# A change to a kernel

A Trainium2 kernel in raw Bass. Each change is traced through the code before it is run; then its result is given, and at the end why.

## The inputs

From the reference program:

~~~python
kernel_name = 'mk_decoder_postln_d1_seqx_r8_eb2bc0'
~~~

The reference program's inputs, by name, type and shape:

~~~text
x: float32 [2, 256, 512]
ctx_4096: float32 [2, 512, 512]
L0_attn_w_attn: float32 [512, 1536]
L0_attn_b_attn: float32 [1536]
L0_attn_w_proj: float32 [512, 512]
L0_attn_b_proj: float32 [512]
L0_xattn_Wq: float32 [512, 4096]
L0_xattn_Wk: float32 [512, 1024]
L0_xattn_Wv: float32 [512, 1024]
L0_xattn_Wo: float32 [4096, 512]
L0_xattn_q_norm_w: float32 [128]
L0_xattn_k_norm_w: float32 [128]
L0_ffn_up: float32 [16, 32, 128]
L0_ffn_down: float32 [16, 128, 32]
L0_ffn_perm: int32 [512]
~~~

## The kernel

This version passes the check below. Parts that the changes do not touch are left out, as marked.

~~~python
from contextlib import ExitStack
import concourse.bass as bass
from concourse import mybir
P = 128
ALU = mybir.AluOpType
ACT = mybir.ActivationFunctionType
AX = mybir.AxisListType
F32 = mybir.dt.float32
F32R = mybir.dt.float32r
I32 = mybir.dt.int32
B, S, D = 2, 256, 512
TOK = B * S
TT = TOK // P
# ... lines 14 to 17 left out
SA_HEADS, SA_DIM = 32, 16
SA_SCALE = 1.0 / SA_DIM
SLOPES = [2.0 ** (-(h + 1) / 4) for h in range(SA_HEADS)]
MASKED = -1e36
XH, KVH, HD = 32, 8, 128
GRP = XH // KVH
KEYS = C + S
KTL = KEYS // P
HALF = KEYS // 2
X_SCALE = float(HD) ** -0.5
RMS_EPS = 1e-6
FH, FD, FM = 16, 32, 128
HPT = P // FD
def three_passes(nc, out, a_hi, a_lo, b_hi, b_lo, first, last):
    nc.tensor.matmul(out, a_hi, b_hi, start=first, stop=False)
    nc.tensor.matmul(out, a_hi, b_lo, start=False, stop=False)
# ... lines 34 to 41 left out
    def sem(self, name):
        return self.ctx.enter_context(self.nc.semaphore(name))
HB = SA_HEADS * B
PER_TILE = P // SA_DIM
# ... lines 46 to 49 left out
def order_of_work():
    order = [("S", 0)]
    q, skipped = 0, set()
    for n in range(HB):
        if n + 1 < HB:
            order.append(("S", n + 1))
        if q not in skipped and (q % PARTS == 2 or q % (2 * PARTS) == PARTS + 4):
            skipped.add(q)
# ... lines 58 to 74 left out
    for q in range(q, ROWS * PARTS + 5):
# ... lines 76 to 78 left out
        order += [("Q", j) for j in range(TT) if q == ROWS * PARTS + (-1, 1, 4, 4)[j]]
# ... lines 80 to 87 left out
def self_attention_and_keys(nc, d, k):
    with ExitStack() as ctx:
# ... lines 90 to 99 left out
        v, att = k.q_sq, k.q
# ... lines 101 to 109 left out
        bias = t.sb("alibi", [P, 2, S])
        s_sb = t.sb("s_self", [P, 2, 3 * P])
        pT = t.sb("pT_self", [P, 2, 3 * P])
        mx = t.sb("mx_self", [P, 2, 2])
        nm = t.sb("nm_self", [P, 2, 2])
# ... lines 115 to 123 left out
        k_raw = t.sb("k_raw", [P, KVH, HD])
        k_sq = t.sb("k_sq", [P, KVH // 2, HD])
# ... lines 126 to 128 left out
        k_nrm = t.sb("k_nrm", [P, KVH, HD])
        kT_st = t.sb("kT_st", [P, 2, KVH, P])
        v_st = t.sb("v_st", [P, 2, KVH, HD])
        x, bank, ident = k.x, k.bank, k.ident
# ... lines 133 to 140 left out
        qk_ps, q_out, k_out = t.sem("qk_ps"), t.sem("q_out"), t.sem("k_out")
        v_ps, v_out = t.sem("v_ps"), t.sem("v_out")
        bias_made = t.sem("alibi_made")
        s_ps, s_half, s_out = t.sem("s_ps_self"), t.sem("s_half_self"), t.sem("s_out_self")
        nm_made, p_made = t.sem("nm_made_self"), t.sem("p_made_self")
        pt_ps, pt_out, o_ps = t.sem("pt_ps_self"), t.sem("pt_out_self"), t.sem("o_ps_self")
        rinv_made, att_out = t.sem("rinv_made_self"), t.sem("att_out")
        at_ps, at_hi, at_lo = t.sem("at_ps_self"), t.sem("at_hi_self"), t.sem("at_lo_self")
        y_ps, y_sum, y_stats, y_mv = t.sem("y_ps1"), t.sem("y_sum1"), t.sem("y_stats1"), t.sem("y_mv1")
        var_made, rstd_made, x1_made = t.sem("var_made1"), t.sem("rstd_made1"), t.sem("x1_made")
        x1t_ps, x1t_hi, x1t_lo = t.sem("x1t_ps"), t.sem("x1t_hi"), t.sem("x1t_lo")
        c_in = [t.sem("c_in0"), t.sem("c_in1")]
        ct_ps, ct_hi, ct_lo = t.sem("ct_ps"), t.sem("ct_hi"), t.sem("ct_lo")
        g_ps = t.sem("group_ps")
        kg_out, ksq_made, kss_made, kms_made = t.sem("kg_out"), t.sem("ksq_made"), t.sem("kss_made"), t.sem("kms_made")
# ... lines 156 to 164 stand in the diff
        ORDER = order_of_work()
        pairs = [(h, b) for h in range(SA_HEADS) for b in range(B)]
        GH = KVH // 2
        def tokens(j):
            return slice(j * P, (j + 1) * P)
        def split_of(p, i):
            return (w_hi[:, SLOT[p], i, :], w_lo[:, SLOT[p], i, :]) if p < 7 else (k.wq_hi[:, i, :], k.wq_lo[:, i, :])
        @block.sync
        def _(sp):
            def load_weights(p):
                name, g = (("w_attn", 0), ("w_attn", 1), ("w_attn", 2), ("Wk", 0), ("Wk", 1), ("Wv", 0), ("Wv", 1),
                           ("w_proj", 0), ("Wq", 0))[p]
                for i in range(KT):
                    split = KT * (p - 1) + i + 1
                    if p > 0 and split <= EARLY:
# ... lines 180 to 201 left out
            v_view = k.v_dram.rearrange("h p (n e) -> p h n e", e=HD)
            k_view = k.kT_dram.rearrange("h p (n e) -> p h n e", e=P)
            for n in range(ROWS):
                at = n % 2 * KTL + n // 2
# ... lines 206 to 212 left out
                sp.dma_start(v_view[:, :, at, :], v_st[:, n % 2, :, :]).then_inc(v_store[n % 2], 16)
                sp.wait_ge(kt_out, 2 * n + 2)
                sp.dma_start(k_view[:, :, at, :], kT_st[:, n % 2, :, :]).then_inc(k_store[n % 2], 16)
# ... lines 216 to 220 left out
        def _(pool):
# ... lines 222 to 236 left out
            def alibi(h):
                if h >= 2:
                    pool.wait_ge(s_out, 2 * (h - 1))
                nc.gpsimd.tensor_scalar(bias[:, h % 2, :], rel[:], SLOPES[h] / SA_SCALE, 1.0, ALU.mult, ALU.mult)\
# ... lines 241 to 259 left out
        def _(act):
# ... lines 261 to 267 left out
            def exponentials(n):
                h, b = pairs[n]
                act.wait_ge(nm_made, n + 1)
                for qt, (a, e) in enumerate(((0, P), (P, 3 * P))):
                    nc.scalar.activation(s_sb[:, n % 2, a:e], s_sb[:, n % 2, a:e], ACT.Exp,
                                         bias=nm[:, n % 2, qt:qt + 1], scale=SA_SCALE,
                                         accum_out=rsum[:, 2 * b + qt, h:h + 1]).then_inc(p_made, 1)
            def part(n, r):
                if r in (2, 4):
                    g = r // 2 - 1
                    w = slice(GH * g, GH * (g + 1))
                    if n >= 1:
# ... lines 280 to 282 left out
                        nc.scalar.activation(kT_st[:, (n - 1) % 2, w, :].rearrange("p h e -> p (h e)"),
                                             bank[:, TRANSPOSED, :], ACT.Copy, scale=nw[:]).then_inc(kt_out, 1)
# ... lines 285 to 307 left out
            for m in range(KT):
                act.wait_ge(qk_ps, m + 1)
                nc.scalar.activation(qT[:, m, :], bank[:, 4 + m, :], ACT.Identity, bias=cols[:, m:m + 1])\
# ... lines 311 to 322 left out
            for what, a in ORDER:
                if what == "S":
                    exponentials(a)
# ... lines 326 to 344 left out
                elif what == "Q":
                    act.wait_ge(q_ps, a + 1)
                    nc.scalar.activation(k.q[:, a, :], bank[:, a, :], ACT.Copy).then_inc(q_rows_out, 1)
        @block.vector
        def _(dve):
# ... lines 350 to 355 left out
            nc.vector.tensor_scalar(odd[:], even[:], -1.0, 1.0, ALU.mult, ALU.add).then_inc(mask, 1)
# ... lines 357 to 364 left out
            def softmax_shift(n):
# ... lines 366 to 368 left out
                for qt, (a, e, rel0) in enumerate(((0, P, P), (P, 3 * P, 0))):
                    nc.vector.tensor_tensor_reduce(out=s_sb[:, n % 2, a:e], in0=bank[:, n % 2, a:e],
                                                   in1=bias[:, h % 2, rel0:S], scale=1.0, scalar=-3e38,
                                                   op0=ALU.add, op1=ALU.max,
                                                   accum_out=mx[:, n % 2, qt:qt + 1])\
# ... lines 374 to 376 left out
                nc.vector.tensor_scalar(nm[:, n % 2, :], mx[:, n % 2, :], -SA_SCALE, None, ALU.mult)\
# ... lines 378 to 383 left out
            def take_attention(m):
                w = slice(PER_TILE * m, PER_TILE * (m + 1))
# ... lines 386 to 389 left out
                nc.vector.tensor_tensor(att[:, :, m * P:(m + 1) * P].rearrange("p t (h e) -> p t h e", e=SA_DIM),
                                        bank[:, 4, :].rearrange("p (t h e) -> p t h e", t=TT, e=SA_DIM),
                                        rinv[:, :, w].rearrange("p t (h a) -> p t h a", a=1)
                                        .to_broadcast([P, TT, PER_TILE, SA_DIM]), ALU.mult).then_inc(att_out, 1)
# ... lines 394 to 399 left out
            def part(n, r):
# ... lines 401 to 404 left out
                if r in (3, 5):
                    g = r // 2 - 1
                    dve.wait_ge(ksq_made, 2 * n + g + 1)
                    nc.vector.tensor_reduce(k_ss[:, GH * g:GH * (g + 1)], k_sq[:], AX.X, ALU.add).then_inc(kss_made, 1)
                if r == 5:
                    dve.wait_ge(kss_made, 2 * n + 2)
                    nc.vector.tensor_scalar(k_ms[:], k_ss[:], 1.0 / HD, RMS_EPS, ALU.mult, ALU.add).then_inc(kms_made, 1)
# ... lines 412 to 415 left out
                elif r == 7:
# ... lines 417 to 419 left out
                    nc.vector.tensor_tensor(k_nrm[:], k_raw[:], k_inv[:].rearrange("p (h a) -> p h a", a=1)
                                            .to_broadcast([P, KVH, HD]), ALU.mult).then_inc(knrm_made, 1)
# ... lines 422 to 429 left out
            nc.vector.tensor_tensor(nw[:], cols[:, 2 * KT:2 * KT + 1], cols[:, 2 * KT + 1:2 * KT + 2], ALU.mult)\
# ... lines 431 to 434 left out
            for m in range(KT):
                dve.wait_ge(qk_ps, KT + m + 1)
                for dst, keep in ((kT_even, even), (kT_odd, odd)):
                    nc.vector.tensor_scalar(dst[:, m, :], bank[:, 4 + m, :], cols[:, KT + m:KT + m + 1],
                                            keep[:], ALU.add, ALU.mult).then_inc(k_out, 1)
            context_lo(0)
            for what, a in vector_order(ORDER):
# ... lines 442 to 454 left out
                elif what == "Y":
                    done = LN_ORDER.index(a) + 1
                    dve.wait_ge(y_ps, done)
                    nc.vector.tensor_tensor(x[:, a, :], bank[:, a, :], x[:, a, :], ALU.add).then_inc(y_sum, 1)
                    dve.wait_ge(y_sum, done)
                    nc.vector.bn_stats(stats[:, a, :], x[:, a, :]).then_inc(y_stats, 1)
                    dve.wait_ge(y_stats, done)
                    nc.vector.bn_aggr(mv[:, a, :], stats[:, a, :]).then_inc(y_mv, 1)
                    dve.wait_ge(y_mv, done)
                    nc.vector.tensor_scalar(var[:, a:a + 1], mv[:, a, 1:2], LN_EPS, None, ALU.add).then_inc(var_made, 1)
                elif what == "LN":
                    dve.wait_ge(rstd_made, LN_ORDER.index(a) + 1)
                    nc.vector.tensor_scalar(x[:, a, :], x[:, a, :], mv[:, a, 0:1], rstd[:, a:a + 1],
                                            ALU.subtract, ALU.mult).then_inc(x1_made, 1)
                elif what == "XT":
                    done = LN_ORDER.index(a) + 1
                    dve.wait_ge(x1t_hi, done)
                    nc.vector.tensor_tensor(xT_lo[:, :, tokens(a)], bank[:, a, :].rearrange("p (k t) -> p k t", k=KT),
                                            f32(xT_hi[:, :, tokens(a)]), ALU.subtract).then_inc(x1t_lo, 1)
                elif what == "WQ":
                    for i in range(KT):
# ... lines 476 to 494 stand in the diff
            for j in range(TT):
                pe.wait_ge(x_in[j], 16)
                for i in range(KT):
                    last = nc.tensor.transpose(bank[:, j, tokens(i)], x[:, j, i * P:(i + 1) * P], ident[:])
                last.then_inc(xt_ps, 1)
            pe.wait_ge(xt_lo, TT)
            for m in range(2 * KT):
                if m == 1:
                    pe.wait_ge(bias_in, 64)
                    nc.tensor.transpose(bank[:, 7, 0:2 * KT + 2], col_rows[:], ident[0:2 * KT + 2, 0:2 * KT + 2])\
                        .then_inc(col_ps, 1)
                if m == 3:
                    pe.wait_ge(col_out, 1)
                if m >= KT:
                    pe.wait_ge(q_out, m - KT + 1)
# ... lines 510 to 524 left out
            def scores(n):
                h, b = pairs[n]
                m, r = h // PER_TILE, 32 * (h % PER_TILE // 2)
                keys = kT_odd if h % 2 else kT_even
                if n >= 2:
                    pe.wait_ge(s_out, n - 1)
                nc.tensor.matmul(bank[:, n % 2, 0:P], qT[r:r + 32, m, b * S:b * S + P],
                                 keys[r:r + 32, m, b * S:b * S + P], start=True, stop=True)
                nc.tensor.matmul(bank[:, n % 2, P:3 * P], qT[r:r + 32, m, b * S + P:b * S + S],
                                 keys[r:r + 32, m, b * S:b * S + S], start=True, stop=True).then_inc(s_ps, 1)
# ... lines 535 to 541 left out
            def weigh_values(n):
                h, b = pairs[n]
                w = slice(h * SA_DIM, (h + 1) * SA_DIM)
# ... lines 545 to 547 left out
                for qt, kt, start, stop in ((0, 0, True, True), (1, 0, True, False), (1, 1, False, True)):
                    at = (2 * b + qt) * P + h % PER_TILE * SA_DIM
                    last = nc.tensor.matmul(bank[:, 4, at:at + SA_DIM], pT[:, n % 2, tokens(qt + kt)],
# ... lines 551 to 599 left out
            for what, a in ORDER:
                if what == "S":
                    scores(a)
# ... lines 603 to 626 left out
                        last = nc.tensor.transpose(bank[:, a, tokens(i)], x[:, a, i * P:(i + 1) * P], ident[:])
                    last.then_inc(x1t_ps, 1)
                elif what == "Q":
                    if a == 0:
                        pe.wait_ge(x1t_lo, TT)
                        pe.wait_ge(wq_los, KT)
                    for i in range(KT):
                        last = three_passes(nc, bank[:, a, :], xT_hi[:, i, tokens(a)], xT_lo[:, i, tokens(a)],
                                            k.wq_hi[:, i, :], k.wq_lo[:, i, :], i == 0, i == KT - 1)
                    last.then_inc(q_ps, 1)
UNITS = 2 * B
UT = 4
TILES = UNITS * UT
PIECE = 4
RING = 3
FILLERS = ((("W", 2), ("QT", 2), ("QT", 3), ("W", 3)),
# ... lines 643 to 648 stand in the diff
    def __init__(self, i, first=False, more=True, ahead=True):
        self.i, self.first, self.more, self.ahead = i, first, more, ahead
        begin, shift = (self.BEFORE, 0) if first else (self.BEFORE - 2 + self.EACH * i, self.BEFORE - 2)
        shift = self.BEFORE if first else shift
        self.use, self.bank = {}, {}
        n = 0
        for s in range(UNITS):
            for what, a in self.tensor_order(s):
                if what in ("T", "Q", "QT", "W"):
                    self.use[s, what, a] = begin + n
                    self.bank[s, what, a] = 4 + (shift + n) % RING
                    n += 1
        self.end = begin + n
# ... lines 662 to 668 stand in the diff
        return kept
    def scored(self, s):
        return self.more or s < UNITS - 1
    def tensor_order(self, s):
        f = self.fillers(s)
        order = [("T", 0), ("S", 0), ("T", 1), f[0], f[1], ("T", 2), ("O", 0), ("S", 1), ("T", 3), ("O", 1),
                 ("S", 2), ("T", 4), ("O", 2), ("S", 3), ("T", 5), ("O", 3), f[2], f[3], ("O", 4), ("O", 5)]
        return [e for e in order if e is not None and (e[0] != "S" or self.scored(s))]
    def scalar_order(self, s):
        f = self.fillers(s)
        order = [("T", 0), ("T", 1), ("E", 0), f[0], f[1], ("T", 2), ("T", 3), ("E", 1), ("T", 4), ("E", 2),
                 ("T", 5), ("E", 3), f[2], f[3], ("O", 0)]
        return [e for e in order if e is not None and (e[0] != "E" or self.scored(s))]
    def vector_order(self, s):
        f = self.fillers(s)
# ... lines 684 to 687 left out
def cross_attention(nc, d, k):
    with ExitStack() as ctx:
# ... lines 690 to 697 left out
        wo_raw = t.sb("wo_raw", [P, GRP, D])
        wo_hi = t.sb("wo_hi", [P, GRP, D], F32R)
        wo_lo = t.sb("wo_lo", [P, GRP, D], F32R)
        q, q_sq, q_ss, q_ms, q_inv, q_rms, minus_half = k.q, k.q_sq, k.q_ss, k.q_ms, k.q_inv, k.q_rms, k.minus_half
        qT_hi = t.sb("qT_hi", [P, GRP, TOK], F32R)
        qT_lo = t.sb("qT_lo", [P, GRP, TOK], F32R)
        prob = t.sb("prob", [P, 2 * UT, KEYS])
        mx = t.sb("x_mx", [P, 2 * UT])
        nm = t.sb("x_nm", [P, 2 * UT])
        rsum = t.sb("x_rsum", [P, 2 * UT])
        rinv = t.sb("x_rinv", [P, 2 * UT])
        pT_hi = t.sb("pT_hi", [P, KTL, UT * P], F32R)
        pT_lo = t.sb("pT_lo", [P, KTL, UT * P], F32R)
        oT_hi = t.sb("oT_hi", [P, GRP, TOK], F32R)
        oT_lo = t.sb("oT_lo", [P, GRP, TOK], F32R)
        x, bank, ident = k.x, k.bank, k.ident
        k_in = k.k_in
        v_in = [t.sem("xv_in0"), t.sem("xv_in1")]
        wq_in, wo_in = t.sem("wq_in"), t.sem("wo_in")
        piece_hi = t.sem("piece_hi")
        k_split, v_split, wq_split, wo_split = t.sem("xk_split"), t.sem("xv_split"), t.sem("wq_split"), t.sem("wo_split")
        ring_full = t.sem("ring_full")
# ... lines 720 to 725 stand in the diff
        s_full, mx_made, nm_made = t.sem("s_full"), t.sem("x_mx_made"), t.sem("x_nm_made")
        exp_made, rinv_made, prob_made = t.sem("exp_made"), t.sem("x_rinv_made"), t.sem("prob_made")
        pt_his = t.sem("pt_his")
        o_full, o_his, o_out = t.sem("o_full"), t.sem("o_his"), t.sem("o_out")
        x_stats, x_mv, var_made, rstd_made, x2_made = (t.sem("x_stats"), t.sem("x_mv"), t.sem("x_var"), t.sem("x_rstd"),
                                                       t.sem("x2_made"))
        perm_in, index_made, perm_made, matrix_made = (t.sem("perm_in"), t.sem("index_made"), t.sem("perm_made"),
                                                       t.sem("matrix_made"))
        perm_row_i, perm_row, index_row = wq_raw[:, 0, :].bitcast(I32), wq_raw[:, 1, :], wq_raw[:, 2, :]
        perm_cols_i, perm_cols = wq_raw[:, 3, 0:KT].bitcast(I32), wq_raw[:, 3, KT:2 * KT]
        index_col = wq_raw[:, 3, 2 * KT:3 * KT]
        block = ctx.enter_context(nc.Block())
        def turns(eng, body):
            body(Turn(0, first=True))
            with eng.Fori(1, KVH - 2) as i:
                body(Turn(i))
            body(Turn(KVH - 2, ahead=False))
            body(Turn(KVH - 1, more=False, ahead=False))
        def first_bank(use):
            return 4 + use % RING
        last_use = Turn(KVH - 1, more=False, ahead=False).end
# ... lines 747 to 749 left out
        def column(u, j):
            g, tt = tile_of(u, j)
            return slice(tt * GRP + g, tt * GRP + g + 1)
        def columns(b):
            return slice(2 * b * GRP, 2 * (b + 1) * GRP)
        @block.sync
        def _(sp):
            wq_view = d["Wq"].rearrange("(k p) (h n) -> h p k n", p=P, n=D)
            wo_view = d["Wo"].rearrange("(h g p) n -> h p g n", p=HD, g=GRP)
# ... lines 759 to 804 left out
        def _(pool):
            awaited = pool.alloc_register("awaited")
            def wait_alone(sem, value):
                if not isinstance(value, int):
                    pool.reg_mov(awaited, value)
                    value = awaited
                pool.wait_ge(begun, 1)
                pool.wait_ge(sem, value)
            def split(hi, lo, raw, count, done):
                nc.gpsimd.tensor_scalar(hi, raw, 1.0, 1.0, ALU.mult, ALU.mult).then_inc(piece_hi, 1)
                pool.wait_ge(piece_hi, count + 1)
                nc.gpsimd.tensor_tensor(lo, raw, f32(hi), ALU.subtract).then_inc(done, 1)
            def keys(b, piece, i, count):
                w = slice(piece * HALF, (piece + 1) * HALF)
                wait_alone(k_in[b], 16 * i + 16)
                split(k_hi[:, b, w], k_lo[:, b, w], k_raw[b][:, w], count, k_split)
            def values(b, piece, i, count):
                w = slice(piece * HALF, (piece + 1) * HALF)
                wait_alone(v_in[b], 16 * i + 16)
                split(v_hi[:, b, w], v_lo[:, b, w], v_raw[:, b, w], count, v_split)
            def query_weights(piece, i, count):
                wait_alone(wq_in, 16 * i)
                split(wq_hi[:, piece, :], wq_lo[:, piece, :], wq_raw[:, piece, :], count, wq_split)
            def output_weights(piece, i, count):
                wait_alone(wo_in, 16 * i + 16)
                split(wo_hi[:, piece, :], wo_lo[:, piece, :], wo_raw[:, piece, :], count, wo_split)
            def inverse_rms(b, i):
                pool.wait_ge(ms_made, 2 * i + b - 1)
                nc.gpsimd.tensor_tensor(q_inv[:, columns(b)], q_ms[:, columns(b)], minus_half[:, columns(b)], ALU.pow)\
                    .then_inc(inv_made, 1)
            def norm(n, s):
# ... lines 836 to 841 stand in the diff
            for j in range(UT):
                norm(j, j)
                if j % 2:
                    keys(1, j // 2, 0, 2 + j // 2)
            for p in range(PIECE):
                query_weights(p, 1, PIECE + p)
            def body(turn):
                i, c = turn.i, turn.pieces
                def norms(s, tiles):
                    for j in tiles:
                        norm(TILES * i + UT * (s + 1) + j, UT * ((s + 1) % 2) + j)
                norms(0, (0,))
                if not turn.first:
                    wait_alone(o_full, UNITS * i)
                values(1, 0, i, c)
# ... lines 857 to 863 stand in the diff
                output_weights(2, i, c + 4)
                norms(1, (1, 2, 3))
                output_weights(3, i, c + 5)
                if turn.more:
                    for p in range(2):
                        keys(0, p, i + 1, c + 6 + p)
                norms(2, (0,))
                if turn.more:
                    wait_alone(o_full, UNITS * i + 2)
                    values(0, 0, i + 1, c + 8)
                norms(2, (1, 2, 3))
                if turn.more:
                    inverse_rms(0, i + 1)
                    values(0, 1, i + 1, c + 9)
                    for p in range(2):
                        keys(1, p, i + 1, c + 10 + p)
                    norms(3, (0,))
                    if turn.ahead:
                        wait_alone(ring_full, turn.use[3, "Q", 3] + 1)
# ... lines 883 to 898 left out
            for i in range(KT):
                nc.gpsimd.tensor_scalar(k.gather[:, i, :], perm_row, index_col[:, i:i + 1], None, ALU.is_equal)\
                    .then_inc(matrix_made, 1)
                nc.gpsimd.tensor_scalar(k.scatter[:, i, :], index_row, perm_cols[:, i:i + 1], None, ALU.is_equal)\
                    .then_inc(matrix_made, 1)
            for i in range(TT):
                pool.wait_ge(var_made, i + 1)
                nc.gpsimd.tensor_tensor(k.rstd[:, i:i + 1], k.var[:, i:i + 1], minus_half[:, 0:1], ALU.pow)\
                    .then_inc(rstd_made, 1)
        @block.scalar
        def _(act):
            def take_queries(tt, use, at):
                act.wait_ge(ring_full, use + 1)
                nc.scalar.activation(q[:, tt, :], bank[:, at, :], ACT.Copy).then_inc(q_out, 1)
            def split_queries(tt, use, at):
# ... lines 914 to 924 stand in the diff
            act.wait_ge(k_in[0], 16)
            for p in range(2):
# ... lines 927 to 939 stand in the diff
                                .then_inc(pt_his, 1)
                        elif what == "Q":
                            take_queries(a, turn.use[s, what, a], turn.bank[s, what, a])
                        elif what == "QT":
                            split_queries(a, turn.use[s, what, a], turn.bank[s, what, a])
                        elif what == "O":
                            act.wait_ge(o_full, UNITS * i + s + 1)
                            g, rows = 2 * (s % 2), slice(s // 2 * S, (s // 2 + 1) * S)
                            nc.scalar.activation(oT_hi[:, g:g + 2, rows], bank[:, 7, :].rearrange("p (g t) -> p g t", g=2),
                                                 ACT.Copy).then_inc(o_his, 1)
            turns(act, body)
        @block.vector
        def _(dve):
            nc.vector.memset(flag[:], 0.0).then_inc(begun, 1)
            def sum_squares(tt, i, use, at):
                dve.wait_ge(q_out, TT * i + tt + 1 - TT)
                for g in range(GRP):
                    w = slice(g * HD, (g + 1) * HD)
                    nc.vector.tensor_tensor_reduce(out=q_sq[:, tt, w], in0=bank[:, at, w], in1=q[:, tt, w],
                                                   scale=1.0, scalar=0.0, op0=ALU.mult, op1=ALU.add,
                                                   accum_out=q_ss[:, tt * GRP + g:tt * GRP + g + 1])\
                        .then_inc(ring_out if g == GRP - 1 else ss_part, 1)
                if tt % 2:
                    dve.wait_ge(ss_part, (GRP - 1) * (TT * i + tt + 1 - TT))
                    dve.wait_ge(ring_out, use + 1)
                    nc.vector.tensor_scalar(q_ms[:, columns(tt // 2)], q_ss[:, columns(tt // 2)], 1.0 / HD, RMS_EPS,
                                            ALU.mult, ALU.add).then_inc(ms_made, 1)
            def query_scales(b, i):
                dve.wait_ge(inv_made, 2 * i + b - 1)
                nc.vector.tensor_scalar(q_rms[:, columns(b)], q_inv[:, columns(b)], X_SCALE, None, ALU.mult)\
                    .then_inc(rms_made, 1)
                dve.wait_ge(rms_made, 2 * i + b - 1)
            def split_queries(tt, i, at):
                dve.wait_ge(qt_his, TT * i + tt + 1)
# ... lines 974 to 983 stand in the diff
                                        ALU.mult, ALU.mult).then_inc(nm_made, 1)
            def invert_sum(n, u, j):
                s = UT * (u % 2) + j
                dve.wait_ge(exp_made, n + 1)
                nc.vector.reciprocal(rinv[:, s:s + 1], rsum[:, s:s + 1]).then_inc(rinv_made, 1)
# ... lines 989 to 994 stand in the diff
                w = slice(p * HALF, (p + 1) * HALF)
                dve.wait_ge(first_hi, p + 1)
                nc.vector.tensor_tensor(k_lo[:, 0, w], k_raw[0][:, w], f32(k_hi[:, 0, w]), ALU.subtract)\
                    .then_inc(k_split, 1)
            def statistics(i):
                nc.vector.bn_stats(k.stats[:, i, :], x[:, i, :]).then_inc(x_stats, 1)
                dve.wait_ge(x_stats, i + 1)
                nc.vector.bn_aggr(k.mv[:, 0, i, :], k.stats[:, i, :]).then_inc(x_mv, 1)
                dve.wait_ge(x_mv, i + 1)
                nc.vector.tensor_scalar(k.var[:, i:i + 1], k.mv[:, 0, i, 1:2], LN_EPS, None, ALU.add).then_inc(var_made, 1)
            def normalise(i):
                dve.wait_ge(rstd_made, i + 1)
                nc.vector.tensor_scalar(x[:, i, :], x[:, i, :], k.mv[:, 0, i, 0:1], k.rstd[:, i:i + 1],
                                        ALU.subtract, ALU.mult).then_inc(x2_made, 1)
            dve.wait_ge(first_inv, 1)
            nc.vector.tensor_scalar(q_rms[:], q_inv[:], X_SCALE, None, ALU.mult).then_inc(first_rms, 1)
# ... lines 1011 to 1017 stand in the diff
                i = turn.i
                for s in range(UNITS):
# ... lines 1020 to 1026 stand in the diff
                            dve.wait_ge(pt_his, KTL * (UNITS * i + s) + a + 1)
                            nc.vector.tensor_tensor(pT_lo[:, a, :], bank[:, turn.bank[s, what, a], :],
                                                    f32(pT_hi[:, a, :]), ALU.subtract).then_inc(ring_out, 1)
                        elif what == "Q":
                            sum_squares(a, i + 1, turn.use[s, what, a], turn.bank[s, what, a])
                        elif what == "QT":
                            split_queries(a, i if s == 0 else i + 1, turn.bank[s, what, a])
                        elif what == "W":
                            add_output(a, turn.use[s, what, a], turn.bank[s, what, a])
                        elif what == "O":
                            dve.wait_ge(o_his, UNITS * i + s + 1)
                            g, rows = 2 * (s % 2), slice(s // 2 * S, (s // 2 + 1) * S)
                            nc.vector.tensor_tensor(oT_lo[:, g:g + 2, rows],
                                                    bank[:, 7, :].rearrange("p (g t) -> p g t", g=2),
                                                    f32(oT_hi[:, g:g + 2, rows]), ALU.subtract).then_inc(o_out, 1)
                    if s == 0 and not turn.first:
                        query_scales(1, i)
                    if s == 2 and turn.more:
                        query_scales(0, i + 1)
                if not turn.more:
                    dve.wait_ge(ring_out, turn.use[3, "W", 1] + 1)
# ... lines 1048 to 1058 left out
        @block.tensor
        def _(pe):
            def ring_free(use):
                pe.wait_ge(ring_out, use - RING + 1)
            def queries(tt, use, at):
                ring_free(use)
                for m in range(KT):
                    w = slice(tt * P, (tt + 1) * P)
                    last = three_passes(nc, bank[:, at, :], k.x1_hi[:, m, w], k.x1_lo[:, m, w],
                                        wq_hi[:, m, :], wq_lo[:, m, :], m == 0, m == KT - 1)
                last.then_inc(ring_full, 1)
            def transposed_queries(tt, i, use, at, first=False):
                if not first:
                    pe.wait_ge(q_out, TT * i + tt + 1 - TT)
                if not (first and use < RING):
                    ring_free(use)
# ... lines 1075 to 1081 stand in the diff
                    pe.wait_ge(exp_made, n - 1)
# ... lines 1083 to 1089 stand in the diff
                pe.wait_ge(o_out, UNITS * i + 2 * (tt // 2) + 2)
                w = slice(tt * P, (tt + 1) * P)
                ring_free(use)
                for g in range(GRP):
                    last = three_passes(nc, bank[:, at, :], oT_hi[:, g, w], oT_lo[:, g, w],
                                        wo_hi[:, g, :], wo_lo[:, g, :], g == 0, g == GRP - 1)
                last.then_inc(ring_full, 1)
            for tt in range(2):
                transposed_queries(tt, 0, tt, first_bank(tt), first=True)
# ... lines 1099 to 1105 stand in the diff
                    u, b = (s + 1) % UNITS, s // 2
                    for what, a in turn.tensor_order(s):
                        use, at = turn.use.get((s, what, a)), turn.bank.get((s, what, a))
                        if what == "S":
                            if a == 0 and s == 1:
                                pe.wait_ge(k_split, PIECE * i + 4)
                                pe.wait_ge(ring_out, turn.use[0, "QT", 3] + 1)
# ... lines 1113 to 1125 stand in the diff
                        elif what == "O":
                            if a == 0:
                                if not (turn.first and s == 0):
                                    pe.wait_ge(o_out, UNITS * i + s)
                                pe.wait_ge(v_split, PIECE * i + 2 * b + 2)
                            pe.wait_ge(ring_out, turn.use[s, "T", a] + 1)
                            w = slice(a * HD, (a + 1) * HD)
                            last = three_passes(nc, bank[:, 7, :], v_hi[:, b, w], v_lo[:, b, w],
                                                pT_hi[:, a, :], pT_lo[:, a, :], a == 0, a == KTL - 1)
                            if a == KTL - 1:
                                last.then_inc(o_full, 1)
                        elif what == "Q":
                            if a == 0:
                                pe.wait_ge(wq_split, PIECE * i + PIECE)
# ... lines 1140 to 1146 stand in the diff
                                pe.wait_ge(wo_split, PIECE * i + PIECE)
                            output(a, i, use, at)
                if not turn.more:
                    for r in range(2):
                        output(2 + r, i, turn.end + r, last_banks[r])
            turns(pe, body)
AHEAD = 2
UP_AHEAD = 3
def feed_forward(nc, d, k):
    with ExitStack() as ctx:
        t = Tensors(nc, ctx)
        up = t.sb("up_w", [P, FH // HPT, FM])
        up_hi = t.sb("up_hi", [P, FH // HPT, FM], F32R)
        up_lo = t.sb("up_lo", [P, FH // HPT, FM], F32R)
        down = t.sb("down_w", [P, FH // HPT, HPT, FD])
        down_hi = t.sb("down_hi", [P, FH // HPT, HPT, HPT, FD], F32R)
# ... lines 1163 to 1173 left out
        x, bank, ident, gather, scatter = k.x, k.bank, k.ident, k.gather, k.scatter
# ... lines 1175 to 1184 left out
        def tokens(j):
            return slice(j * P, (j + 1) * P)
# ... lines 1187 to 1197 left out
        def _(pool):
            nc.gpsimd.memset(zeros[:], 0.0).then_inc(zero_made, 1)
            pool.wait_ge(up_in, 16)
            nc.gpsimd.tensor_scalar(up_hi[:], up[:], 1.0, 1.0, ALU.mult, ALU.mult).then_inc(up_his, 1)
# ... lines 1202 to 1204 left out
            for i in range(FH // HPT):
                for blocks in (down_hi, down_lo):
                    nc.gpsimd.tensor_scalar(blocks[:, i, :, :, :].rearrange("p q r e -> p (q r e)"), zeros[:], 1.0, 1.0,
                                            ALU.mult, ALU.mult).then_inc(cleared, 1)
            pool.wait_ge(cleared, 2 * FH // HPT)
            pool.wait_ge(down_in, 16)
            for r in range(HPT):
                nc.gpsimd.tensor_scalar(down_hi[:, :, r, r, :], down[:, :, r, :], 1.0, 1.0, ALU.mult, ALU.mult)\
# ... lines 1213 to 1246 left out
        def _(dve):
            def statistics(i):
# ... lines 1249 to 1252 left out
                nc.vector.tensor_scalar(k.var[:, TT + i:TT + i + 1], k.mv[:, 1, i, 1:2], LN_EPS, None, ALU.add)\
                    .then_inc(var_made, 1)
            def normalise(i):
                dve.wait_ge(rstd_made, i + 1)
                nc.vector.tensor_scalar(x[:, i, :], x[:, i, :], k.mv[:, 1, i, 0:1], k.rstd[:, TT + i:TT + i + 1],
                                        ALU.subtract, ALU.mult).then_inc(ln_made, 1)
# ... lines 1259 to 1279 left out
            for i in range(TT):
                dve.wait_ge(z_ps, i + 1)
                nc.vector.tensor_tensor(x[:, i, :], bank[:, i, :], x[:, i, :], ALU.add).then_inc(y_sum, 1)
# ... lines 1283 to 1288 left out
        def _(pe):
# ... lines 1290 to 1293 left out
            def permute(i, b):
                w = slice(b * S, (b + 1) * S)
# ... lines 1296 to 1301 left out
            def up_product(h):
                i, r = h // HPT, slice(FD * (h % HPT), FD * (h % HPT + 1))
# ... lines 1304 to 1332 left out
            for j in range(TT):
                w = slice(j * P, (j + 1) * P)
# ... lines 1335 to 1343 left out
def build(nc, d):
    with ExitStack() as ctx:
# ... lines 1346 to 1354 left out
        k.q_sq = t.sb("q_sq", [P, TT, D])
        k.k_raw0 = t.sb("xk_raw0", [P, KEYS])
        k.k_in = [t.sem("xk_in0"), t.sem("xk_in1")]
        k.q_ss = t.sb("q_ss", [P, TT * GRP])
        k.q_ms = t.sb("q_ms", [P, TT * GRP])
        k.q_inv = t.sb("q_inv", [P, TT * GRP])
        k.q_rms = t.sb("q_rms", [P, TT * GRP])
        k.minus_half = t.sb("minus_half", [P, TT * GRP])
# ... lines 1363 to 1369 left out
        k.bank = ctx.enter_context(nc.psum_tensor("bank", [P, 8, 512], F32))
        k.kT_dram = nc.dram_tensor("kT_by_head", [KVH, HD, B * KEYS], F32, kind="Internal").ap()
# ... lines 1372 to 1392 left out
~~~

## The check

Each version is built for the chip and then run in the instruction-level simulator with its race detector on. The run must end, and the outputs must be finite and agree with the reference within bounds. A version can fail by a data race, a semaphore race, a deadlock, NaN or inf, wrong values, a read of memory that it has not written, or a refusal by the build. The simulator fills memory that was never written with NaN and refuses most reads of bytes that still belong to an earlier tile.

## Change 1, to the kernel above

~~~diff
--- before.py
+++ after.py
@@ -156,9 +156,7 @@
         kinv_made, knrm_made = t.sem("kinv_made"), t.sem("knrm_made")
         vg_out = t.sem("vg_out")
         kt_ps, kt_out = t.sem("kt_ps"), t.sem("kt_out")
-        wq_los, q_ps, q_rows_out, ss_part, ss_last = (t.sem("wq_los"), t.sem("q_ps_cross"), t.sem("q_rows_out"),
-                                                      t.sem("ss_part1"), t.sem("ss_last1"))
-        ms_made = t.sem("ms_made1")
+        wq_los, q_ps, q_rows_out, ss_part = t.sem("wq_los"), t.sem("q_ps_cross"), t.sem("q_rows_out"), t.sem("ss_part1")
         k_store = [t.sem("k_store0"), t.sem("k_store1")]
         v_store = [t.sem("v_store0"), t.sem("v_store1")]
         block = ctx.enter_context(nc.Block())
@@ -476,19 +474,14 @@
                         dve.wait_ge(w_his, KT * 8 + i + 1)
                         nc.vector.tensor_tensor(k.wq_lo[:, i, :], w_raw[:, i, :], f32(k.wq_hi[:, i, :]), ALU.subtract)\
                             .then_inc(wq_los, 1)
-                elif what == "Q":
+                elif what == "Q" and a < TT - 1:
                     dve.wait_ge(q_rows_out, a + 1)
                     for g in range(GRP):
                         w = slice(g * HD, (g + 1) * HD)
                         nc.vector.tensor_tensor_reduce(out=k.q_sq[:, a, w], in0=bank[:, a, w], in1=k.q[:, a, w],
                                                        scale=1.0, scalar=0.0, op0=ALU.mult, op1=ALU.add,
                                                        accum_out=k.q_ss[:, a * GRP + g:a * GRP + g + 1])\
-                            .then_inc(ss_last if g == GRP - 1 else ss_part, 1)
-                    if a == TT - 1:
-                        dve.wait_ge(ss_part, (GRP - 1) * TT)
-                        dve.wait_ge(ss_last, TT)
-                        nc.vector.tensor_scalar(k.q_ms[:], k.q_ss[:], 1.0 / HD, RMS_EPS, ALU.mult, ALU.add)\
-                            .then_inc(ms_made, 1)
+                            .then_inc(ss_part, 1)
         @block.tensor
         def _(pe):
             pe.wait_ge(const, 5)
@@ -643,6 +636,10 @@
            (("Q", 0), None, None, ("Q", 1)),
            (("Q", 2), ("QT", 0), ("QT", 1), ("W", 0)),
            (("Q", 3), None, None, ("W", 1)))
+LAST_FILLERS = ((("W", 2), ("QT", 2), ("QT", 3), None),
+                (("W", 3), None, None, None),
+                (None, None, None, ("W", 0)),
+                (None, None, None, ("W", 1)))
 class Turn:
     BEFORE = 2
     EACH = UNITS * KTL + 2 * TT + TT
@@ -662,7 +659,7 @@
         self.pieces = 2 * PIECE + 4 * PIECE * i - (0 if more else PIECE)
     def fillers(self, s):
         kept = []
-        for f in FILLERS[s]:
+        for f in (FILLERS if self.more else LAST_FILLERS)[s]:
             from_before = s == 0 and f is not None and f[0] == "W"
             of_next = f is not None and (f[0] == "Q" or s == 2 and f[0] == "QT")
             kept.append(None if from_before and self.first or of_next and not self.more else f)
@@ -720,6 +717,7 @@
         ring_out = t.sem("ring_out")
         q_out, qt_his = t.sem("xq_out"), t.sem("qt_his")
         ss_part, ms_made = t.sem("ss_part"), t.sem("ms_made")
+        first_ss, first_ms = t.sem("first_ss"), t.sem("first_ms")
         first_hi, first_inv, first_rms = t.sem("first_keys_hi"), t.sem("first_inv"), t.sem("first_rms")
         flag, begun = t.sb("flag", [P, 1]), t.sem("begun")
         inv_made, rms_made = t.sem("inv_made"), t.sem("rms_made")
@@ -836,6 +834,7 @@
                 wait_alone(rinv_made, n + 1)
                 nc.gpsimd.tensor_scalar(prob[:, s, :], prob[:, s, :], rinv[:, s:s + 1], 1.0, ALU.mult, ALU.mult)\
                     .then_inc(prob_made, 1)
+            pool.wait_ge(first_ms, 1)
             nc.gpsimd.tensor_tensor(q_inv[:], q_ms[:], minus_half[:], ALU.pow).then_inc(first_inv, 1)
             for p in range(2):
                 values(0, p, 0, p)
@@ -857,7 +856,7 @@
                 norms(0, (1, 2, 3))
                 values(1, 1, i, c + 1)
                 if not turn.first:
-                    wait_alone(ring_full, turn.use[0, "W", 3] + 1)
+                    wait_alone(ring_full, turn.use[0 if turn.more else 1, "W", 3] + 1)
                 for p in range(2):
                     output_weights(p, i, c + 2 + p)
                 norms(1, (0,))
@@ -914,11 +913,11 @@
                 act.wait_ge(ring_full, use + 1)
                 nc.scalar.activation(qT_hi[:, :, tt * P:(tt + 1) * P], bank[:, at, :].rearrange("p (g t) -> p g t", g=GRP),
                                      ACT.Copy).then_inc(qt_his, 1)
-            def exponentials(n, u, j):
+            def exponentials(n, u, j, at):
                 s = UT * (u % 2) + j
                 act.wait_ge(nm_made, n + 1)
                 nc.scalar.activation(prob[:, s, :].rearrange("p (a e) -> p a e", a=2),
-                                     bank[:, 2 * (j % 2):2 * (j % 2) + 2, 0:HALF], ACT.Exp, bias=nm[:, s:s + 1],
+                                     bank[:, at:at + 2, 0:HALF], ACT.Exp, bias=nm[:, s:s + 1],
                                      scale=q_rms[:, column(u, j)], accum_out=rsum[:, s:s + 1]).then_inc(exp_made, 1)
             for tt in range(2):
                 split_queries(tt, tt, first_bank(tt))
@@ -927,13 +926,13 @@
                 w = slice(p * HALF, (p + 1) * HALF)
                 nc.scalar.activation(k_hi[:, 0, w], k_raw[0][:, w], ACT.Copy).then_inc(first_hi, 1)
             for j in range(UT):
-                exponentials(j, 0, j)
+                exponentials(j, 0, j, 2 * j)
             def body(turn):
                 i = turn.i
                 for s in range(UNITS):
                     for what, a in turn.scalar_order(s):
                         if what == "E":
-                            exponentials(TILES * i + UT * (s + 1) + a, (s + 1) % UNITS, a)
+                            exponentials(TILES * i + UT * (s + 1) + a, (s + 1) % UNITS, a, 2 * (a % 2))
                         elif what == "T":
                             act.wait_ge(ring_full, turn.use[s, what, a] + 1)
                             nc.scalar.activation(pT_hi[:, a, :], bank[:, turn.bank[s, what, a], :], ACT.Copy)\
@@ -974,10 +973,10 @@
                 w = slice(tt * P, (tt + 1) * P)
                 nc.vector.tensor_tensor(qT_lo[:, :, w], bank[:, at, :].rearrange("p (g t) -> p g t", g=GRP),
                                         f32(qT_hi[:, :, w]), ALU.subtract).then_inc(ring_out, 1)
-            def shift(n, u, j):
+            def shift(n, u, j, at):
                 s = UT * (u % 2) + j
                 dve.wait_ge(s_full, n + 1)
-                nc.vector.reduce_max(mx[:, s:s + 1], bank[:, 2 * (j % 2):2 * (j % 2) + 2, 0:HALF], AX.XY)\
+                nc.vector.reduce_max(mx[:, s:s + 1], bank[:, at:at + 2, 0:HALF], AX.XY)\
                     .then_inc(mx_made, 1)
                 dve.wait_ge(mx_made, n + 1)
                 nc.vector.tensor_scalar(nm[:, s:s + 1], mx[:, s:s + 1], q_rms[:, column(u, j)], -1.0,
@@ -989,6 +988,14 @@
             def add_output(tt, use, at):
                 dve.wait_ge(ring_full, use + 1)
                 nc.vector.tensor_tensor(x[:, tt, :], bank[:, at, :], x[:, tt, :], ALU.add).then_inc(ring_out, 1)
+            for g in range(GRP):
+                w = slice(g * HD, (g + 1) * HD)
+                nc.vector.tensor_tensor_reduce(out=q_sq[:, TT - 1, w], in0=q[:, TT - 1, w], in1=q[:, TT - 1, w],
+                                               scale=1.0, scalar=0.0, op0=ALU.mult, op1=ALU.add,
+                                               accum_out=q_ss[:, (TT - 1) * GRP + g:(TT - 1) * GRP + g + 1])\
+                    .then_inc(first_ss, 1)
+            dve.wait_ge(first_ss, GRP)
+            nc.vector.tensor_scalar(q_ms[:], q_ss[:], 1.0 / HD, RMS_EPS, ALU.mult, ALU.add).then_inc(first_ms, 1)
             for tt in range(2):
                 split_queries(tt, 0, first_bank(tt))
             for p in range(2):
@@ -1011,7 +1018,7 @@
             dve.wait_ge(first_rms, 1)
             for j in range(UT + 1):
                 if j < UT:
-                    shift(j, 0, j)
+                    shift(j, 0, j, 2 * j)
                 if j > 0:
                     invert_sum(j - 1, 0, j - 1)
             def body(turn):
@@ -1020,7 +1027,7 @@
                     u, n = (s + 1) % UNITS, TILES * i + UT * (s + 1)
                     for what, a in turn.vector_order(s):
                         if what == "M":
-                            shift(n + a, u, a)
+                            shift(n + a, u, a, 2 * (a % 2))
                         elif what == "I":
                             invert_sum(n + a, u, a)
                         elif what == "T":
@@ -1075,7 +1082,7 @@
                 for g in range(GRP):
                     last = nc.tensor.transpose(bank[:, at, g * P:(g + 1) * P], q[:, tt, g * HD:(g + 1) * HD], ident[:])
                 last.then_inc(ring_full, 1)
-            def scores(n, u, j, early):
+            def scores(n, u, j, at, early=False):
                 g, tt = tile_of(u, j)
                 b, w = u // 2, slice(tt * P, (tt + 1) * P)
                 if not early:
@@ -1083,7 +1090,7 @@
                 for a_hi, k_part, start, stop in ((qT_hi, k_hi, True, False), (qT_hi, k_lo, False, False),
                                                   (qT_lo, k_hi, False, True)):
                     for c in range(2):
-                        last = nc.tensor.matmul(bank[:, 2 * (j % 2) + c, 0:HALF], a_hi[:, g, w],
+                        last = nc.tensor.matmul(bank[:, at + c, 0:HALF], a_hi[:, g, w],
                                                 k_part[:, b, c * HALF:(c + 1) * HALF], start=start, stop=stop)
                 last.then_inc(s_full, 1)
             def output(tt, i, use, at):
@@ -1099,7 +1106,7 @@
             pe.wait_ge(ring_out, Turn.BEFORE)
             pe.wait_ge(k_split, 2)
             for j in range(UT):
-                scores(j, 0, j, j < 2)
+                scores(j, 0, j, 2 * j, early=True)
             def body(turn):
                 i = turn.i
                 for s in range(UNITS):
@@ -1113,13 +1120,13 @@
                             if a == 0 and s == 3:
                                 pe.wait_ge(k_split, PIECE * i + 6)
                                 pe.wait_ge(ring_out, turn.use[2, "QT", 1] + 1)
-                            scores(TILES * i + UT * (s + 1) + a, u, a, False)
+                            scores(TILES * i + UT * (s + 1) + a, u, a, 2 * (a % 2))
                         elif what == "T":
-                            if a == 0:
-                                pe.wait_ge(prob_made, TILES * i + UT * (s + 1))
                             if not (turn.first and use < RING):
                                 ring_free(use)
                             for j in range(UT):
+                                if a == 0:
+                                    pe.wait_ge(prob_made, TILES * i + UT * s + j + 1)
                                 last = nc.tensor.transpose(bank[:, at, j * P:(j + 1) * P],
                                                            prob[:, UT * (s % 2) + j, a * P:(a + 1) * P], ident[:])
                             last.then_inc(ring_full, 1)
@@ -1140,7 +1147,7 @@
                             queries(a, use, at)
                         elif what == "QT":
                             transposed_queries(a, i if s == 0 else i + 1, use, at, turn.first and s == 0)
-                        elif what == "W" and s == 0:
+                        elif what == "W" and s < 2:
                             output(a, i - 1, use, at)
                         elif what == "W":
                             if a == 0:
~~~

### Trace

1. The hunks, in order.
- Self-attention semaphores: `ss_last` and `ms_made1` go; `ss_part` stays.
- Vector "Q" in self-attention runs only for a = 0..2. The `q_ms` calculation goes.
- `LAST_FILLERS` is new: W2, QT2, QT3 in s=0; W3 in s=1; W0 in s=2; W1 in s=3. `fillers` picks it when `more` is false.
- `first_ss` and `first_ms` are new. Pool waits `first_ms` before the first `pow`.
- Pool's wait for W3 uses index 0 or 1.
- `exponentials`, `shift` and `scores` take `at`. The preamble passes `2 * j`, the body `2 * (a % 2)`.
- Vector squares the last query tile from SBUF in cross-attention, then makes `q_ms`.
- Tensor preamble scores all pass `early=True`, with no `exp_made` wait.
- The tensor "T" wait moves inside the j loop and after `ring_free`, one count per tile.
- The tensor "W" branch takes s < 2 for `i - 1`.

2. Query statistics. Self-attention fills `q_ss` columns 0..11 (GRP = 4, a = 0..2). The new loop fills `(TT - 1) * GRP + g`, columns 12..15, each increment going to `first_ss`. `dve.wait_ge(first_ss, GRP)` then covers those four, and `first_ms` reaches 1 before Pool's `pow`. The new reduction reads `q[:, TT - 1, w]` twice. Scalar wrote it with `nc.scalar.activation(k.q[:, a, :], ...)` in the earlier block, and both inputs start at partition 0, so the quadrant hang in the Trainium skill's VectorE page is not met. The removed waits guarded only the removed `q_ms` write; its replacement sits in a later block. How the block boundary orders the old columns is not in a printed line, but the earlier block's other results are handed over in the same place. No fault is shown here.

3. Last turn, i = 7. Is `use` still consistent? Uses: 24 T, QT2, QT3, and W2, W3, W0, W1, which is 30. The old table without its Q entries and s=2 QT entries also gives 24 + 2 + 4 = 30, so `end` is unchanged. Pool asks for `turn.use[1, "W", 3]`, which exists in this table. Tensor reaches W3 in s=1 after T0, S0 and T1. T0 of s=1 needs `prob_made` up to TILES*i + 8, which Pool's `norms(0, ...)` gives before its W3 wait, so there is no cycle.

4. Does the delayed W3 read overwritten `oT`? W3 reads tt = 3, columns 384..511. The O results of s=0 and s=1 go to rows `s // 2 * S`, which is 0..255. The columns are disjoint. W0 in s=2 still has a == 0 and goes to the branch with `wo_split`, since `what == "W" and s < 2` is false. `use[3, "W", 1]` exists. This place holds. The definition of `last_banks` is left out.

5. Preamble banks. `first_bank(0)` = 4 and `first_bank(1)` = 5 hold the transposed queries. Scores with at = 0, 2, 4, 6 write banks 0-1, 2-3, 4-5, 6-7. Is the query data read out before tile 2 overwrites banks 4-5? `pe.wait_ge(ring_out, Turn.BEFORE)` waits for 2, meaning both `qT_lo` subtractions are complete; each followed its `qt_his`, so Scalar's reads are complete too. Removing the `exp_made` wait for tiles 2 and 3 is harmless among the scores, since the four bank pairs differ.

6. Who next writes banks 6-7? In `Turn(0, first=True)`, begin = 2 and shift = BEFORE = 2. The first entry of `tensor_order(0)` is ("T", 0), so n = 0, use = 2, bank = 4 + 2 % 3 = 6. Tile 3's scores live in banks 6 and 7, columns 0..HALF-1. With KTL = 6 (T runs 0..5), KEYS = 768 and HALF = 384.

7. What holds T0 back? `if not (turn.first and use < RING)` is false for use 2 < 3, so `ring_free` is skipped. The j loop starts at j = 0 with `prob_made >= TILES*0 + UT*0 + 0 + 1` = 1, then transposes into `bank[:, 6, 0:128]`. No other wait stands between `scores(3, ...)` and this transpose: the printed lines run from the preamble loop into body, s = 0, what = "T".

8. Does `prob_made` = 1 imply that tile 3's readers finished? Working back: `prob_made` 1 comes from Pool's `norm(0, 0)`, which waits `rinv_made` 1. That comes from `invert_sum(0, 0, 0)`, which waits `exp_made` 1. That is tile 0's exponential, which waits `nm_made` 1. Vector's preamble order is shift 0; shift 1, invert 0; shift 2, invert 1; shift 3, invert 2; invert 3. Invert 0 is issued before shift 3, so the chain contains neither tile 3's `reduce_max` on `bank[:, 6:8, 0:HALF]` nor its Exp on the same banks. Exp 3 is known complete only at `exp_made` 4.

9. Can other Pool work close it? Before `norm(0, 0)` Pool waits `first_ms`, then runs `values(0, 0, 0, 0)` and `values(0, 1, 0, 1)`, which wait on `v_in`, `begun` and `piece_hi`. None depends on exp 3 or shift 3. These splits may delay Pool in time, but they give no ordering.

10. The later j trips: j = 1 waits 2 and writes columns 128..255; j = 2 waits 3 and writes 256..383, both still in tile 3's range. Only j = 3 waits 4, which implies `exp_made` 4, and it writes 384..511, after the damage. The old single wait for 4 before any transpose would have ordered all four. The Trainium skill's PSUM page also says that TensorE writing while VectorE or ScalarE reads the same bank and quadrant is a collision, so even disjoint columns would not excuse it.

11. Remaining places. T1 has use 3, bank 4, and follows T0's j = 3 wait for `prob_made` 4, so tile 2's readers of banks 4-5 are complete. O0 writes bank 7 later and is covered likewise. S0 of the body writes banks 0-1 with `pe.wait_ge(exp_made, n - 1)`, n = 4, value 3, covering tiles 0 and 1. In later turns T banks 4..6 never meet scores in banks 0..3, and `ring_free` applies. The per-tile wait there guards only the `prob` read: j needs count TILES*i + UT*s + j + 1, which is its own norm. Only the first T0 is exposed.

12. Weighing: no cycle, no shape refusal and no ambiguous semaphore was found. The first fault expected is tensor's transpose of tile 0 into bank 6, unordered with Vector's maximum and Scalar's Exp of tile 3 there. If it lands early, values would also go wrong, but the missing order exists on every schedule, and the race detector should report it first.

Verdict before the run: it fails with a data race (chance of passing: 5 in 100).

### Result

The version failed with a data race.

~~~text
PsumBankConflict: PSUM bank conflict (core 0): DVE READ(bank) and the earlier PE WRITE(bank) both use PSUM bank 6, partitions 0-31, and nothing orders them: the earlier instruction is PE instruction #1546 and engine DVE is only synchronized with PE instructions through #1545.
Prior Instruction I-6091 :  PE Matmult wait:S[prob_made]>=1 out=[dt.float32@bank_set+3072:[[4096, 128], [1, 128]]] in=[dt.float32@ident_set:[[128, 128], [1, 128]], dt.float32@prob_set:[[6144, 128], [1, 128]]] start_tensor_calc=True stop_tensor_calc=True is_transpose=True tile_size=(128, 128) tile_position=(0, 0) 
Current Instruction I-5131 : DVE TensorReduce wait:S[s_full]>=4 out=[dt.float32@x_mx_set+3:[[8, 128], [1, 1]]] in=[dt.float32@bank_set+3072:[[4096, 128], [512, 2], [1, 384]]] op=AluOpType.max axis=AxisListType.XY  update:S[x_mx_made]++1
~~~

## Trying a fix

Steps 7, 8 and 10 found this: PE instruction #1546 is tile 0's transpose under `prob_made` 1, and the DVE reader behind `s_full` 4 is tile 3's maximum on bank 6. The skipped `ring_free` needs a replacement: `exp_made` at `UT`, covering both readers, while `prob_made` stays per tile.

~~~diff
--- before.py
+++ after.py
@@ -1123,5 +1123,7 @@
                             scores(TILES * i + UT * (s + 1) + a, u, a, 2 * (a % 2))
                         elif what == "T":
-                            if not (turn.first and use < RING):
+                            if turn.first and use < RING:
+                                pe.wait_ge(exp_made, UT)
+                            else:
                                 ring_free(use)
                             for j in range(UT):
~~~

The fourth Exp waits `nm_made` 4, which follows tile 3's maximum, so `exp_made` 4 orders both readers of banks 6 and 7 before the first transpose. All four preamble scores are already issued, and the fifth Exp needs a later score, so neither a cycle nor an ambiguous count appears. Banks 4 and 5 are covered too. The remaining risk is a fault elsewhere in the reordered last turn or the moved statistics, whose left-out lines the race had hidden. Chance of passing: 90 in 100.

The patched version passed the check.

The pass confirms that `pe.wait_ge(exp_made, UT)` orders the first `T` transposes behind both readers of tile 3; the patched version was not run on a chip. It cures the fault. The condition holds only for the first turn's use 2, so later turns keep their waits. The first transposes give up overlap with the later preamble exponentials, while the per-tile `prob_made` waits remain. The same count before the j loop as `prob_made` 4 would also order them, but would give up the per-tile waits.

## Why change 1 failed

The rule: a later writer of a bank must be ordered behind all its readers on other engines in the same quadrant. The Trainium skill's PSUM page requires guarding by bank and quadrant. Before the change, the preamble's scores stayed in banks 0 to 3, away from the transposes, and one wait for the full `prob_made` count stood before them all.

A chip could give wrong results: transposes could overwrite tile 3's scores before they are read, and an overlap raises `PSUM_COLLISION`.

The trace in hindsight. Steps 6 to 8 decided it and hold. Step 10 rightly puts the order at count 4.

Step 3's count of 24 + 2 + 4 = 30 recounts correctly, and its claim that Pool's `norms(0, ...)` gives `prob_made` up to TILES*i + 8 holds because `norms(0, (1, 2, 3))` precedes the W3 wait, as printed.

Step 2 left the block boundary open and step 4 left `last_banks` unseen. The patched version keeps these parts and passes, which settles both doubts for the simulator.

To carry over. When a change spreads a preamble over more PSUM banks and also splits one wait for a full count into per-tile waits, find the first later writer of each new bank and check that the waits before its first write together imply that every reader there has finished.
